# A change to a kernel

A Trainium2 kernel in raw Bass for eight cores. Each change is traced through the code before it is run; then its result is given, and at the end why.

## The inputs

From the reference program:

~~~python
kernel_name = 'mk_vit_tower_d4_tok_img256_r4_aff801'
~~~

The reference program's inputs, by name, type and shape, before any split over the cores:

~~~text
x: float32 [8, 64, 128, 64]
L0_tok_W: float32 [64, 1152]
L0_attn_Wq: float32 [64, 64]
L0_attn_bq: float32 [64]
L0_attn_Wk: float32 [64, 64]
L0_attn_bk: float32 [64]
L0_attn_Wv: float32 [64, 64]
L0_attn_bv: float32 [64]
L0_attn_Wo: float32 [64, 64]
L0_attn_bo: float32 [64]
L0_attn_shift_logits: float32 [4, 4]
L0_attn_alibi_slope: float32 [4]
L0_ffn_router_w: float32 [8, 64]
L0_ffn_w1: float32 [8, 64, 64]
L0_ffn_b1: float32 [8, 64]
L0_ffn_w2: float32 [8, 64, 64]
L0_ffn_b2: float32 [8, 64]
L1_attn_Wq: float32 [64, 64]
L1_attn_Wk: float32 [64, 64]
L1_attn_Wv: float32 [64, 64]
L1_attn_Wm: float32 [64, 64]
L1_attn_W1: float32 [128, 128]
L1_attn_W2: float32 [128, 64]
L1_attn_g1: float32 [64]
L1_attn_b1: float32 [64]
L1_attn_g2: float32 [64]
L1_attn_b2: float32 [64]
L1_ffn_Wg: float32 [8, 64]
L1_ffn_bg: float32 [8]
L1_ffn_W1: float32 [8, 256, 64]
L1_ffn_b1: float32 [8, 256]
L1_ffn_W2: float32 [8, 64, 256]
L1_ffn_b2: float32 [8, 64]
L2_attn_Wq: float32 [64, 64]
L2_attn_Wk: float32 [64, 64]
L2_ffn_Wg: float32 [64, 8]
L2_ffn_bg: float32 [8]
L2_ffn_W1: float32 [8, 64, 256]
L2_ffn_b1: float32 [8, 256]
L2_ffn_W2: float32 [8, 256, 64]
L2_ffn_b2: float32 [8, 64]
L3_attn_Wk: float32 [64, 64]
L3_attn_Wv: float32 [64, 64]
L3_attn_Wr: float32 [64, 64]
L3_attn_Wo: float32 [64, 64]
L3_attn_Wk_ffn: float32 [64, 256]
L3_attn_Wv_ffn: float32 [256, 64]
L3_attn_Wr_ffn: float32 [64, 64]
L3_attn_g1: float32 [64]
L3_attn_b1: float32 [64]
L3_attn_g2: float32 [64]
L3_attn_b2: float32 [64]
L3_attn_spatial_decay: float32 [64]
L3_attn_spatial_first: float32 [64]
L3_ffn_W1: float32 [64, 256]
L3_ffn_b1: float32 [256]
L3_ffn_Wg: float32 [256, 8]
L3_ffn_bg: float32 [8]
L3_ffn_Wd: float32 [8, 256, 64]
L3_ffn_bd: float32 [8, 64]
~~~

## The kernel

This version passes the check below. Parts that the changes do not touch are left out, as marked.

~~~python
import math
import numpy as np
import concourse.bass as bass
from concourse import mybir
from contextlib import ExitStack
F32 = mybir.dt.float32
U32 = mybir.dt.uint32
FR = mybir.dt.float32r
ALU = mybir.AluOpType
ACT = mybir.ActivationFunctionType
AX = mybir.AxisListType.X
B = 1
# ... lines 13 to 25 left out
H0, DH0 = 4, 16
# ... lines 27 to 30 left out
NQ = L // QB
# ... lines 32 to 38 left out
IMAGES = {
# ... lines 40 to 49 left out
    "attn3": [("wk", 128), ("wv", 128), ("wr", 128), ("wo", C), ("wkf", HID), ("wvf", 2 * C), ("wrf", C),
              ("g1", 1), ("b1", 1), ("g2", 1), ("b2", 1), ("decay", 1), ("first", 1)],
# ... lines 52 to 59 left out
class Memory:
    def __init__(self, nc, ctx):
# ... lines 62 to 83 left out
        self.pairs = [ctx.enter_context(nc.psum_tensor(f"banks{k}", [128, 1024], F32)) for k in range(4)]
        self.bank = [self.pairs[k // 2][:, 512 * (k % 2):512 * (k % 2) + 512] for k in range(8)]
    def sb(self, name, shape, dt=F32):
        return self.ctx.enter_context(self.nc.sbuf_tensor(name, shape, dt))
class Room:
# ... lines 89 to 94 left out
    def take(self, name, shape, dt=F32):
        rows, *dims = shape
        n = math.prod(dims)
        part = self.all[0:rows, self.at:self.at + n]
# ... lines 99 to 112 left out
def layernorm_vector(nc, dve, mem, m, sems, wait_source=None, part=of_half, begun=False):
    normalise(nc, dve, mem, lambda g: part(mem.h[:, 0], g), lambda g: part(mem.xn, g), m, sems, wait_source, part,
              begun=begun)
def statistics(nc, dve, mem, source, g, m, sems, part):
    steps = sems["ln_steps"]
    bs, mv, at = part(mem.bs, g), part(mem.mv, g), 6 * m + 2 * g
    for k in range(TT // 2):
        ins = nc.vector.bn_stats(bs[:, k, :], source(g)[:, k])
    ins.then_inc(steps, 1)
    dve.wait_ge(steps, at + 1)
    for k in range(TT // 2):
        ins = nc.vector.bn_aggr(mv[:, k, :], bs[:, k, :])
    ins.then_inc(steps, 1)
def normalise(nc, dve, mem, source, out, m, sems, wait_source=None, part=of_half, doubled=False, begun=False):
# ... lines 127 to 146 left out
def layernorm_scalar(nc, act, mem, m, sems, part=of_half, scale=1.0, eps=None):
# ... lines 148 to 158 left out
def fill(nc, mem, bank, n):
    for _ in range(n):
        nc.tensor.matmul(bank[:, 0:256], mem.zeros[:, 0:128], mem.zeros[:], start=True, stop=True)
# ... lines 162 to 168 left out
    mem.open = []
# ... lines 170 to 179 left out
def weights_of(mem, stage):
    return lambda name, rows=slice(0, 128): image_part(mem, stage, name, rows)
def stage_tok(nc, mem, ctx, x, images):
# ... lines 183 to 186 left out
    S = open_sems(nc, mem, "tok", ("x_first", "x_second", "edge", "zeroed", "fold_psum", "folded",
                                   "tokens_psum", "tokens_ready", "turned", "kept"))
# ... lines 189 to 230 left out
        to, part = fold_part(1)
# ... lines 232 to 245 left out
        to, part = fold_part(0)
# ... lines 247 to 253 left out
    def on_tensor(pe):
# ... lines 255 to 263 left out
        fill(nc, mem, mem.bank[5], 5)
# ... lines 265 to 285 left out
def image_part(mem, stage, name, rows=slice(0, 128)):
    at, n = columns(stage)[0][name]
    return mem.images[stage][rows, at:at + n]
XT_SEMS = ("turned", "xt_ready")
def turn_pairs(nc, pe, tokens, mem, S, banks, part=of_half):
# ... lines 291 to 318 left out
def gate_vector(nc, dve, mem, S, gate, scores, bias, whole=False):
    lg, m8, i8, dif, ex, wtop, hot, cw = gate.lg, gate.m8, gate.i8, gate.dif, gate.ex, gate.wtop, gate.hot, gate.cw
    k = [0]
    def step(ins):
        k[0] += 1
        ins.then_inc(S["gate"], 1)
# ... lines 325 to 334 left out
    for t in range(TT):
        ins = nc.vector.max(m8[:, t, :], lg[:, t, :])
    step(ins)
    own()
    carry_wait(nc, mem)
    for t in range(TT):
        ins = nc.vector.max_index(i8[:, t, :], m8[:, t, :], lg[:, t, :])
    step(ins)
    if gate.top2:
# ... lines 344 to 354 left out
        ins = nc.vector.tensor_tensor(cw[:], hot[:, 0], hot[:, 1], ALU.add)
        if whole:
            ins.then_inc(S["weights_ready"], 1)
            return
        step(ins)
# ... lines 360 to 412 left out
def stage_moe0(nc, mem, ctx, stage, before):
# ... lines 414 to 422 left out
    S = open_sems(nc, mem, stage, LN_SEMS + XT_SEMS + GATE_SEMS + (
        "hidden", "hid_ready", "cwt_zeroed", "cwt_psum", "cwt_ready", "spread_psum", "weighed", "ot_psum", "ot_ready", "out_psum",
        "h_plus_xn", "kept"))
    HB, SC, T = mem.pairs[0:2], mem.bank[4:6], mem.bank[6:8]
    CB = (mem.pairs[2], mem.pairs[0], mem.pairs[1], mem.pairs[3])
# ... lines 428 to 432 left out
    def on_vector(dve):
# ... lines 434 to 438 left out
        for p in range(PAIRS):
            dve.wait_ge(S["hid_ready"], p + 1)
            dve.wait_ge(S["spread_psum"], p + 1)
            nc.vector.tensor_tensor(hid[:, p], hid[:, p], CB[p][:], ALU.mult).then_inc(S["weighed"], 1)
# ... lines 443 to 461 left out
    def on_tensor(pe):
        pe.wait_ge(mem.loaded[stage], 16)
        fill(nc, mem, mem.bank[0], 11)
# ... lines 465 to 467 left out
        for p in range(PAIRS):
            if p >= 2:
                pe.wait_ge(S["hid_ready"], p - 1)
                fill(nc, mem, HB[p % 2], 1)
            first_layer(nc, pe, w("w1"), xt, p, HB[p % 2]).then_inc(S["hidden"], 1)
        turn_gates(nc, pe, S, gate, mem, T)
        fill(nc, mem, SC[1], 2)
        pe.wait_ge(S["cwt_ready"], 2)
        pe.wait_ge(S["hid_ready"], PAIRS)
        for p in range(PAIRS):
            spread_gates(nc, pe, mem, cwt, p, CB[p]).then_inc(S["spread_psum"], 1)
# ... lines 479 to 493 left out
def stage_moe_wide(nc, mem, ctx, stage, before):
    PAIRS, CHUNKS, UNITS, RING = E // 2, 2 * E, E, 6
    LAST = PAIRS - 1
# ... lines 497 to 505 left out
    S = open_sems(nc, mem, stage, LN_SEMS + XT_SEMS + GATE_SEMS + (
        "hidden", "hid_ready", "half_experts", "experts", "ys_ready", "y_turned", "weighed", "added", "summed", "kept"))
    HB, SC, T = mem.pairs[0:2], mem.bank[4:6], mem.bank[6:8]
    Y, YT = mem.pairs[2], mem.pairs[3]
# ... lines 510 to 521 left out
        mem.begin[stage] = begin
# ... lines 523 to 530 left out
        layernorm_vector(nc, dve, mem, 0, S, input_ready(dve, before), begun=begun)
# ... lines 532 to 586 left out
    def on_tensor(pe):
        fill(nc, mem, mem.bank[4], 19 if relu else 7)
# ... lines 589 to 631 left out
        first, second = UNITS - 2, UNITS - 1
# ... lines 633 to 637 left out
        half_unit(first, 0)
        half_unit(second, 0).then_inc(S["experts"], 1)
        half_unit(first, 1)
# ... lines 641 to 647 left out
def stage_moe3(nc, mem, ctx, stage, before, out):
# ... lines 649 to 658 left out
    S = open_sems(nc, mem, stage, LN_SEMS + XT_SEMS + GATE_SEMS + (
        "hidden", "hid_ready", "experts", "weighed", "summed", "parted", "folding", "folded", "cwt_psum", "cwt_ready", "bias_psum", "h_plus_bias", "kept"))
    HB, SC, T = mem.pairs[0:2], mem.bank[4], mem.bank[6:8]
    Y = (mem.bank[5], *mem.bank[0:4])
# ... lines 663 to 667 left out
    mem.begin[stage] = begin
# ... lines 669 to 677 left out
    def store(queue, r, half):
        rows = slice(64 * half, 64 * half + 64)
        queue.dma_start(out[0].rearrange("(v k s r) c -> r s v k c", k=4, s=2, r=2)[r, half],
                        of_parity(mem.h[rows, 0], r)).then_inc(mem.stored, 16)
# ... lines 682 to 729 left out
    def on_scalar(act):
# ... lines 731 to 742 left out
        for n, j in enumerate(BY_SCALAR):
# ... lines 744 to 746 left out
            for e in range(E):
                ins = nc.scalar.activation(parts[:, n % 2, e], Y[j % 5][:, C * e:C * e + C], ACT.Copy,
                                           scale=gate.cw[:, j, e:e + 1])
            ins.then_inc(S["parted"], 1)
        act.wait_ge(S["kept"], 2)
        store(act, 1, 1)
    def on_tensor(pe):
        fill(nc, mem, mem.bank[7], 8)
# ... lines 755 to 758 left out
        def score():
            fill(nc, mem, CT, 2)
# ... lines 761 to 792 left out
def stage_attn2(nc, mem, ctx, stage, before):
# ... lines 794 to 803 left out
    part = sb("part", [128, 2, 128])
    S = open_sems(nc, mem, stage, LN_SEMS + XT_SEMS + (
        "projected", "q_even", "q_odd", "k_ready", "scored", "topped", "exped", "p_turned", "pt_ready", "mixed",
        "part_ready", "gathered", "recip", "added"))
# ... lines 808 to 817 left out
    mem.begin[stage] = begin
    def on_pool(pool):
        pass
    def on_vector(dve):
# ... lines 822 to 825 left out
        def maximum(u):
            dve.wait_ge(S["scored"], u + 1)
            nc.vector.tensor_reduce(top[:, u:u + 1], SC[u % 2][:], AX, ALU.max, negate=True).then_inc(S["topped"], 1)
# ... lines 829 to 837 left out
        for u in range(TT + 3):
            if u < TT:
                maximum(u)
# ... lines 841 to 875 left out
    def on_tensor(pe):
        fill(nc, mem, TQ[0], 9)
# ... lines 878 to 886 left out
        def score(u):
# ... lines 888 to 892 left out
            for half in range(2):
                rows = rows_of(half)
                last = nc.tensor.matmul(SC[u % 2][:, cols(half)], qs[rows, at:at + 128], ks[rows], start=True, stop=True)
# ... lines 896 to 914 left out
        def gather(u):
            pe.wait_ge(S["part_ready"], u + 1)
            nc.tensor.matmul(TQ[u % 2][:, 128:128 + C], part[:, u % 2], image_part(mem, "moe0", "fold"),
                             start=True, stop=True).then_inc(S["gathered"], 1)
        score(0)
        for u in range(TT + 3):
# ... lines 921 to 924 left out
            if 3 <= u <= TT:
                gather(u - 3)
            if 2 <= u <= TT + 1:
                mix(u - 2)
            if u > TT:
                gather(u - 3)
    return Stage((S["added"], 4, 8), on_pool, on_vector, on_scalar, on_tensor)
def stage_attn1(nc, mem, ctx, stage, before):
# ... lines 933 to 944 left out
    S = open_sems(nc, mem, stage, LN_SEMS + XT_SEMS + (
        "ones", "relu", "q_psum", "q_parts", "q_feat", "kv_psum", "k_parts", "k_feat", "v_ready", "kv_sum", "kvm_ready",
# ... lines 947 to 1011 left out
    def on_scalar(act):
# ... lines 1013 to 1022 left out
        act.wait_ge(S["q_psum"], 1)
# ... lines 1024 to 1035 left out
    def on_tensor(pe):
        def tile(k):
            return slice(128 * k, 128 * k + 128)
        fill(nc, mem, UP[1], 6)
# ... lines 1040 to 1049 left out
        last.then_inc(S["q_psum"], 1)
# ... lines 1051 to 1058 left out
        fill(nc, mem, UP[1], 2)
# ... lines 1060 to 1066 left out
        fill(nc, mem, UP[1], 5)
# ... lines 1068 to 1078 left out
        fill(nc, mem, UP[1], 7)
# ... lines 1080 to 1090 left out
        fill(nc, mem, KV[0], 1)
# ... lines 1092 to 1098 left out
class Attn0:
    def __init__(self, mem, ctx):
# ... lines 1101 to 1112 left out
        self.qd = sb("qd", [128, NQ, H0, QB])
# ... lines 1114 to 1118 left out
def attn0_zero(nc, pool, mem):
# ... lines 1120 to 1124 left out
    nc.gpsimd.memset(own.qd[:], 0.0).then_inc(zeroed, 1)
# ... lines 1126 to 1128 left out
    for n, first in enumerate(SHIFTS):
        last = SHIFTS[n + 1] if n < 3 else L
        pool.wait_ge(zeroed, 6 + n)
        nc.gpsimd.memset(own.xs[C:C + 1, first:last], n + 1.0).then_inc(zeroed, 1)
    for n, (part, block_at) in enumerate(((64, NQ - 2), (32, NQ - 1), (64, NQ - 1))):
# ... lines 1134 to 1155 left out
    dve.wait_ge(steps, 7)
    nc.vector.reciprocal(own.wrec[:], own.ws[:, 0:1]).then_inc(steps, 1)
    nc.vector.tensor_copy(own.kt[:, 0:SMAX], w("left"))
    nc.vector.tensor_copy(own.kt[:, SMAX + L:LP], w("right"))
    dve.wait_ge(mem.loaded["ident"], 16)
    nc.vector.tensor_copy(own.ident[:], mem.ident[:])
    dve.wait_ge(steps, 8)
    nc.vector.tensor_scalar(own.ratio[:], own.ws[:], own.wrec[:], None, ALU.mult)
def attn0_setup_scalar(nc, act, mem):
    own = mem.attn0
    act.wait_ge(own.steps, 3)
    nc.scalar.activation(own.setup[:, 0], image_part(mem, "attn0", "shift"), ACT.Exp, bias=own.smax[:]
                         ).then_inc(own.exped, 1)
    nc.scalar.activation(own.setup[:, 1], image_part(mem, "attn0", "svals"), ACT.Exp, scale=own.nslope[:]
                         ).then_inc(own.exped, 1)
def stage_attn0(nc, mem, ctx, stage, before):
    sb = lambda n, s, d=F32: ctx.enter_context(nc.sbuf_tensor(f"{stage}_{n}", s, d))
    w = weights_of(mem, stage)
    own = mem.attn0
    CUT = L // 2 + WINDOW
    xp, xs, bq, ratio, qd, kt, vw, ctx_t, cn = (own.xp, own.xs, own.bq, own.ratio, own.qd, own.kt, own.vw, own.ctx_t,
                                                own.cn)
    twice = sb("twice", [128, TT, 2, C])
    near, far = sb("near", [C, CUT + 8]), sb("far", [C, L - CUT + 8])
    top = sb("top", [128, 2, 4])
    e = sb("e", [128, 2, 4, SW])
    p = sb("p", [128, 2, 4, KW])
    pt = sb("pt", [KW, 2, 512])
    rec = sb("rec", [128, 2, 4])
    sel = sb("sel", [128, 2, 4, QB])
    S = open_sems(nc, mem, stage, LN_SEMS + (
        "turned", "xp_even", "xp_odd", "near_ready", "far_ready", "xs_near", "xs_far", "q_psum", "k_psum", "q_first", "q_low", "q_second", "k_first",
        "k_second", "v_psum", "v_scalar", "v_vector", "scored", "topped", "exped", "mixing", "mixed", "in_window",
        "p_turned", "pt_ready", "pt_masked", "valued", "rec_ready", "sel_ready", "cn_ready", "cn_second", "ctx_psum", "ctx_ready",
        "out_psum", "added"))
    TB = mem.bank[0:2]
    SB = mem.bank[2:4]
    PB = mem.bank[4:6]
    CB = mem.bank[6:8]
    VB = (CB[0], CB[1], TB[0], TB[1])
    NG = NQ // 4
    LAST = NG - 1
    def tokens_of(buffer, half):
        return buffer[:, SMAX:SMAX + L].rearrange("c (v s n) -> c s n v", s=2, n=8)[:, half]
    def by_patch(bank):
        return bank.rearrange("c (n v) -> c n v", n=8)
    def sums(n):
        return CB[n % 2][:, 0:4 * (C + 1)].rearrange("p (b c) -> p b c", c=C + 1)
    def head_rows(hd):
        return slice(QB * hd, QB * hd + QB)
    def quarter(bank, part):
        return bank[:, 256 * part:256 * part + 256].rearrange("c (b q) -> c b q", q=QB)
    def value_part(m):
        return vw[:, 8 * m:8 * m + 8, 0:C], VB[m][0:KW, :].rearrange("p (b c) -> p b c", c=C)
    def on_pool(pool):
        pool.wait_ge(S["xp_odd"], 1)
        pool.wait_ge(S["xp_even"], 1)
        nc.gpsimd.tensor_tensor(near[:], xp[0:C, 4:CUT + 12], xp[0:C, 0:CUT + 8], ALU.add).then_inc(S["near_ready"], 1)
        pool.wait_ge(S["near_ready"], 1)
        nc.gpsimd.tensor_tensor(xs[0:C, 0:CUT], near[:, 8:8 + CUT], near[:, 0:CUT], ALU.add).then_inc(S["xs_near"], 1)
        nc.gpsimd.tensor_tensor(far[:], xp[0:C, CUT + 4:L + 12], xp[0:C, CUT:L + 8], ALU.add).then_inc(S["far_ready"], 1)
        pool.wait_ge(S["far_ready"], 1)
        nc.gpsimd.tensor_tensor(xs[0:C, CUT:L], far[:, 8:8 + L - CUT], far[:, 0:L - CUT], ALU.add).then_inc(S["xs_far"], 1)
        def keep_window(n):
            pool.wait_ge(S["mixed"], n + 1)
            nc.gpsimd.tensor_tensor(p[:, n % 2], p[:, n % 2], w("keep").unsqueeze(1).to_broadcast([128, 4, KW]),
                                    ALU.mult).then_inc(S["in_window"], 1)
        def scale_selection(n):
            pool.wait_ge(S["rec_ready"], n + 1)
            if n >= 2:
                pool.wait_ge(S["ctx_psum"], n - 1)
            nc.gpsimd.tensor_tensor(sel[:, n % 2], w("selq").unsqueeze(1).to_broadcast([128, 4, QB]),
                                    per_tile(rec[:, n % 2], QB), ALU.mult).then_inc(S["sel_ready"], 1)
        for n in range(NG + 3):
            if n < LAST:
                keep_window(n)
            if n >= 3:
                scale_selection(n - 3)
    def on_vector(dve):
        normalise(nc, dve, mem, lambda g: of_half(mem.h[:, 0], g), lambda g: of_half(twice, g), 0, S,
# ... lines 1236 to 1246 stand in the diff
            dve.wait_ge(S["scored"], n + 1)
            nc.vector.tensor_reduce(top[:, n % 2], SB[n % 2][:, 0:4 * SW].rearrange("p (b c) -> p b c", c=SW), AX,
                                    ALU.max, negate=True).then_inc(S["topped"], 1)
        def mix(n):
            dve.wait_ge(S["exped"], 4 * n + 4)
            if n >= 2:
                dve.wait_ge(S["p_turned"], n - 1)
            for k in range(1, 4):
                at = SMAX - SHIFTS[k]
                if k == 1:
                    so_far = e[:, n % 2, :, SMAX:SMAX + KW]
                else:
                    dve.wait_ge(S["mixing"], 2 * n + k - 1)
                    so_far = p[:, n % 2]
                nc.vector.scalar_tensor_tensor(p[:, n % 2], e[:, n % 2, :, at:at + KW], ratio[:, k:k + 1], so_far, ALU.mult,
                                               ALU.add).then_inc(S["mixing" if k < 3 else "mixed"], 1)
        def divide(n):
            dve.wait_ge(S["valued"], n + 1)
# ... lines 1265 to 1272 stand in the diff
        maximum(0)
# ... lines 1274 to 1279 stand in the diff
                nc.vector.tensor_copy(to, part).then_inc(S["v_vector"], 1)
            if 0 <= n - 4 < LAST - 2:
                divide(n - 4)
            if n - 1 < NG:
                mix(n - 1)
            if n == NG:
                divide(LAST - 2)
                dve.wait_ge(S["p_turned"], NG)
                dve.wait_ge(S["valued"], LAST - 1)
                nc.vector.tensor_tensor(pt[:, LAST % 2].rearrange("p (g q) -> p g q", q=QB),
                                        PB[LAST % 2][0:KW].rearrange("p (g q) -> p g q", q=QB),
                                        w("keept")[0:KW].unsqueeze(1).to_broadcast([KW, 16, QB]), ALU.mult
                                        ).then_inc(S["pt_masked"], 1)
            if n - 4 >= LAST - 1:
                divide(n - 4)
        dve.wait_ge(S["rec_ready"], NG)
        dve.wait_ge(S["ctx_psum"], LAST - 1)
        for hd in range(H0 // 2, H0):
            rows, cols = head_rows(hd), slice(DH0 * hd, DH0 * hd + DH0)
            ins = nc.vector.tensor_copy(cn[rows, LAST % 2, :, cols], sums(LAST)[rows, :, cols])
        ins.then_inc(S["cn_second"], 1)
        dve.wait_ge(S["out_psum"], 1)
        for g in range(2):
            half = of_half(mem.h[:, 0], g)
            nc.vector.tensor_tensor(half, half, SB[0][:, 256 * g:256 * g + 256].rearrange("p (t c) -> p t c", c=C), ALU.add
                                    ).then_inc(S["added"], 1)
    def on_scalar(act):
        act.wait_ge(own.zeroed, 13)
        layernorm_scalar(nc, act, mem, 0, S)
        table_of(nc, mem, ACT.Exp)
        act.wait_ge(S["turned"], 1)
        nc.scalar.activation(tokens_of(xp, 0), by_patch(TB[0]), ACT.Copy).then_inc(S["xp_even"], 1)
        def queries(u, heads, ready):
            act.wait_ge(S["q_psum"], u // 2 + 1)
            for hd in range(heads):
                rows = head_rows(hd)
# ... lines 1316 to 1322 stand in the diff
        def values(m):
            to, part = value_part(m)
            act.wait_ge(S["v_psum"], m + 1)
            nc.scalar.activation(to, part, ACT.Copy).then_inc(S["v_scalar"], 1)
        def exponentials(n):
            act.wait_ge(S["topped"], n + 1)
            if n >= 2:
                act.wait_ge(S["mixed"], n - 1)
            for k in range(4):
                nc.scalar.activation(e[:, n % 2, k, :], SB[n % 2][:, SW * k:SW * k + SW], ACT.Exp,
                                     bias=top[:, n % 2, k:k + 1]).then_inc(S["exped"], 1)
        def weights(n):
            act.wait_ge(S["p_turned"], n + 1)
            if n >= 2:
                act.wait_ge(S["valued"], n - 1)
            nc.scalar.activation(pt[:, n % 2], PB[n % 2][0:KW], ACT.Copy).then_inc(S["pt_ready"], 1)
        def own_heads(n):
            act.wait_ge(S["rec_ready"], n + 1)
            if n >= 2:
                act.wait_ge(S["ctx_psum"], n - 1)
            for hd in range(H0 if n < LAST else H0 // 2):
                rows, cols = head_rows(hd), slice(DH0 * hd, DH0 * hd + DH0)
                ins = nc.scalar.activation(cn[rows, n % 2, :, cols], sums(n)[rows, :, cols], ACT.Copy)
            ins.then_inc(S["cn_ready"], 1)
        def context(half):
            act.wait_ge(S["ctx_psum"], 4 * half + 4)
            nc.scalar.activation(
                ctx_t[0:C, :].rearrange("c (r m v) -> c r m v", r=2, m=8)[:, :, :, 32 * half:32 * half + 32],
                TB[half][0:C, :].rearrange("c (v m r) -> c r m v", m=8, r=2), ACT.Copy).then_inc(S["ctx_ready"], 1)
        for n in range(NG + 4):
            if n < NG:
                exponentials(n)
            if n == 1:
                values(0)
                values(1)
# ... lines 1358 to 1371 stand in the diff
        context(1)
    def on_tensor(pe):
        pe.wait_ge(mem.loaded[stage], 16)
        pe.wait_ge(mem.loaded["pos"], 16)
        for half in range(2):
            nc.tensor.matmul(PB[half], w("pos_row", slice(0, 1)), mem.pos[:, 512 * half:512 * half + 512],
                             start=True, stop=False)
        fill(nc, mem, SB[0], 6)
        for half in range(2):
            pe.wait_ge(S["xn_ready"], half + 1)
            places = TB[half].rearrange("c (q p r v) -> c q r p v", q=2, p=2, r=2)
            for i in range(TT // 2):
                last = nc.tensor.transpose(places[:, i // 2, i % 2],
                                           twice[:, 4 * half + i].rearrange("p a c -> p (a c)"), mem.ident[:])
            last.then_inc(S["turned"], 1)
        fill(nc, mem, SB[0], 3)
        pe.wait_ge(S["xp_even"], 1)
        pe.wait_ge(S["xp_odd"], 1)
        def product(bank, name, rows, half, start, ready):
            cols = slice(SMAX + 512 * half, SMAX + 512 * half + 512)
            nc.tensor.matmul(bank, w(name, rows), xp[rows, cols], start=start, stop=True).then_inc(ready, 1)
        product(TB[0], "wq", rows_of(0), 0, True, S["q_psum"])
        product(PB[0], "wk", rows_of(1), 0, False, S["k_psum"])
        product(PB[1], "wk", rows_of(1), 1, False, S["k_psum"])
        product(TB[1], "wq", rows_of(0), 1, True, S["q_psum"])
        def values(m):
            for b in range(8 * m, 8 * m + 8):
                last = nc.tensor.matmul(VB[m][0:KW, C * (b % 8):C * (b % 8) + C], xs[:, QB * b:QB * b + KW],
                                        w("wv", slice(0, C + 1)), start=True, stop=True)
            last.then_inc(S["v_psum"], 1)
        def score(n):
            if n >= 2:
                pe.wait_ge(S["exped"], 4 * (n - 1))
# ... lines 1405 to 1410 stand in the diff
                             start=True, stop=False)
            for k in range(4):
                b = 4 * n + k
                last = nc.tensor.matmul(SB[n % 2][:, SW * k:SW * k + SW],
                                        qd[:, b].rearrange("p h q -> p (h q)"), kt[:, QB * b:QB * b + SW],
                                        start=False, stop=(k == 3))
            last.then_inc(S["scored"], 1)
        def turn(n):
            if n < LAST:
                pe.wait_ge(S["in_window"], n + 1)
            else:
                pe.wait_ge(S["mixed"], n + 1)
            if n >= 2:
                pe.wait_ge(S["pt_ready"], n - 1)
            for k in range(4):
                last = nc.tensor.transpose(PB[n % 2][0:KW, 128 * k:128 * k + 128], p[:, n % 2, k, :], mem.ident[:])
            last.then_inc(S["p_turned"], 1)
        def value(n):
            if n < LAST:
                pe.wait_ge(S["pt_ready"], n + 1)
            else:
                pe.wait_ge(S["pt_masked"], 1)
            if n >= 2:
                pe.wait_ge(S["cn_ready"], n - 1)
            else:
                pe.wait_ge(S["v_scalar"], n + 1)
            if n == 4:
                pe.wait_ge(S["v_scalar"], 3)
            if n == 6:
                pe.wait_ge(S["v_vector"], 1)
            for k in range(4):
                last = nc.tensor.matmul(CB[n % 2][:, (C + 1) * k:(C + 1) * k + C + 1],
                                        pt[:, n % 2, 128 * k:128 * k + 128], vw[:, 4 * n + k, :],
                                        start=True, stop=True)
            last.then_inc(S["valued"], 1)
        def gather(n):
            pe.wait_ge(S["cn_ready"], n + 1)
            if n == LAST:
                pe.wait_ge(S["cn_second"], 1)
            pe.wait_ge(S["sel_ready"], n + 1)
            if n == 0:
                pe.wait_ge(S["v_scalar"], 3)
            if n == 4:
                pe.wait_ge(S["v_vector"], 1)
            for k in range(4):
                at = 128 * (n % 4) + QB * k
                last = nc.tensor.matmul(TB[n // 4][0:C, at:at + QB], cn[:, n % 2, k, :], sel[:, n % 2, k],
                                        start=True, stop=True)
            last.then_inc(S["ctx_psum"], 1)
        pe.wait_ge(S["k_first"], 1)
        score(0)
        score(1)
        pe.wait_ge(S["xs_near"], 1)
        values(0)
        score(2)
        values(1)
        score(3)
        pe.wait_ge(S["xs_far"], 1)
        values(2)
        turn(0)
        for n in range(3, NG):
            turn(n - 2)
            if n + 1 < NG:
# ... lines 1474 to 1486 stand in the diff
        value(LAST - 1)
        gather(5)
        value(LAST)
        fill(nc, mem, SB[0], 1)
        gather(LAST - 1)
        fill(nc, mem, SB[0], 1)
        gather(LAST)
        fill(nc, mem, SB[0], 2)
        pe.wait_ge(S["ctx_ready"], 2)
        for u in range(TT):
            at = 512 * (u % 2) + 128 * (u // 2)
            last = nc.tensor.matmul(SB[0][:, C * u:C * u + C], ctx_t[:, at:at + 128], w("wo", slice(0, C + 1)),
                                    start=True, stop=True)
        last.then_inc(S["out_psum"], 1)
    return Stage((S["added"], 1, 2), on_pool, on_vector, on_scalar, on_tensor)
def stage_attn3(nc, mem, ctx, stage, before):
    first_half, second_half = slice(0, C), slice(C, 128)
    sb = mem.attn_room.clear()
    w = weights_of(mem, stage)
    x0, z, x1 = sb("x0", [128, TT, C]), sb("z", [128, TT, C]), sb("x1", [128, TT, C])
    ve0, rs0 = sb("ve0", [128, TT]), sb("rs0", [128, TT])
    ht = sb("ht", [128, HALF])
    wu, wrow = sb("wu", [128, 2]), sb("wrow", [128, HALF])
    o, p, q = (sb(n, [128, HALF + 1]) for n in ("o", "p", "q"))
    a1, e1, a2, e2, top, ev, num, den, sr = (
        sb(n, [128, HALF]) for n in ("a1", "e1", "a2", "e2", "top", "ev", "num", "den", "sr"))
    sy = sb("sy", [128, HALF])
    h2 = sb("h2", [128, HALF])
    relu, kk = sb("relu", [128, 4, HALF]), sb("kk", [128, 2, L])
    th, gated = sb("th", [128, 2, TT // 2, C]), sb("gated", [128, TT, C])
    S = open_sems(nc, mem, stage, LN_SEMS + (
        "consts", "x0_var", "x0_rstd", "x0_ready", "turned", "ht_ready", "kvr", "wkv", "logs", "exps", "sr_ready",
        "sy_ready", "x1_psum", "x1_ready", "turned2", "h2_ready", "up", "relu_ready", "kk_ready", "gate_psum",
        "th_ready", "down", "h_plus_x1", "gated", "kept"))
    ZT = mem.bank[0:2]
    K, VALUE, R = mem.bank[2:5]
    X1 = mem.bank[0:2]
    GATE = mem.bank[0:2]
    DOWN = (mem.bank[2], mem.bank[3])
    ZT2 = mem.bank[2:4]
    UP = mem.bank[4:8]
    def in_halves(t, half, r):
        return t[C * half:C * half + C].rearrange("c (v m two) -> c two m v", m=8, two=2)[:, r]
    def bank_half(bank, half, rows):
        return bank_mv(bank[rows])[:, :, V // 2 * half:V // 2 * (half + 1)]
    def by_tile(bank):
        return bank.rearrange("p (t c) -> p t c", c=C)
    def begin(dve):
        input_ready(dve, before)(0)
        statistics(nc, dve, mem, lambda g: of_parity(mem.h[:, 0], g), 0, 0, S, of_parity)
    mem.begin[stage] = begin
    def on_pool(pool):
        pass
        pool.wait_ge(S["ln_steps"], 4)
        nc.gpsimd.tensor_tensor(ve0[:], mem.mv[:, :, 1], mem.eps[:], ALU.add).then_inc(S["x0_var"], 1)
        pool.wait_ge(S["x0_var"], 1)
        nc.gpsimd.tensor_tensor(rs0[:], ve0[:], mem.halves[:], ALU.pow).then_inc(S["x0_rstd"], 1)
        pool.wait_ge(S["x1_ready"], 2)
        nc.gpsimd.tensor_tensor(mem.h[:, 0], mem.h[:, 0], x1[:], ALU.add).then_inc(S["h_plus_x1"], 1)
    def on_vector(dve):
        normalise(nc, dve, mem, lambda r: of_parity(mem.h[:, 0], r), lambda r: of_parity(z, r), 0, S,
                  input_ready(dve, before), of_parity, begun=True)
        nc.vector.memset(o[first_half, 0:1], -1e38)
        nc.vector.memset(p[first_half, 0:1], 0.0)
        nc.vector.memset(q[first_half, 0:1], 0.0)
        nc.vector.tensor_scalar(wu[:, 0:1], w("decay"), 1.0 / L, None, ALU.mult)
        nc.vector.tensor_scalar(wu[:, 1:2], w("first"), 1.0 / L, None, ALU.mult).then_inc(S["consts"], 1)
        dve.wait_ge(S["consts"], 1)
        nc.vector.tensor_copy(wrow[:], wu[:, 0:1].to_broadcast([128, HALF])).then_inc(S["consts"], 1)
        dve.wait_ge(S["turned"], 2)
        for half in range(2):
            nc.vector.tensor_scalar(in_halves(ht, half, 1), bank_half(ZT[1], half, first_half), w("g1")[first_half],
                                    w("b1")[first_half], ALU.mult, ALU.add).then_inc(S["ht_ready"], 1)
        dve.wait_ge(S["x0_rstd"], 1)
        nc.vector.tensor_tensor(x0[:], mem.xc[:], per_tile(rs0[:]), ALU.mult).then_inc(S["x0_ready"], 1)
        done = [0]
        def step(ins):
            done[0] += 1
            ins.then_inc(S["wkv"], 1)
            return done[0]
        ahead, behind = slice(0, HALF), slice(1, HALF + 1)
        def scan(state, half, decay, add, first, op0, op1):
            rows = slice(C * half, C * half + C)
            return step(nc.vector.tensor_tensor_scan(state[rows, behind], decay[rows], add[rows],
                                                     state[rows, 0:1] if half else first, op0, op1))
# ... lines 1572 to 1618 left out
        for r in range(2):
            for half in range(2):
                ins = nc.vector.scalar_tensor_tensor(
                    bank_half(sy, half, rows_of(r)), in_halves(sr, half, r), 1.0,
                    in_halves(num, half, r), ALU.add, ALU.mult)
            ins.then_inc(S["sy_ready"], 1)
# ... lines 1625 to 1672 left out
    def on_tensor(pe):
        def columns_of(u):
            return slice(C * u, C * u + C)
        for r in range(2):
            if r == 0:
                fill(nc, mem, K, 9)
# ... lines 1679 to 1682 left out
        fill(nc, mem, UP[3], 3)
        pe.wait_ge(S["ht_ready"], 4)
        for bank, name in ((K, "wk"), (VALUE, "wv"), (R, "wr")):
            nc.tensor.matmul(bank, w(name), ht[:], start=True, stop=True).then_inc(S["kvr"], 1)
        fill(nc, mem, UP[3], 43)
# ... lines 1688 to 1693 left out
        fill(nc, mem, UP[3], 11)
# ... lines 1695 to 1700 left out
        fill(nc, mem, UP[3], 1)
# ... lines 1702 to 1712 left out
        fill(nc, mem, DOWN[0], 3)
# ... lines 1714 to 1723 left out
        mem = Memory(nc, ctx)
# ... lines 1725 to 1785 left out
def weight_images(a):
# ... lines 1787 to 1791 left out
    def both(image, name, value, c0=0):
# ... lines 1793 to 1855 left out
    for name, key in (("g1", "g1"), ("b1", "b1"), ("g2", "g2"), ("b2", "b2"), ("decay", "spatial_decay"),
                      ("first", "spatial_first")):
        both("attn3", name, np.asarray(a["L3_attn_" + key]).reshape(C, 1))
    def spread(m):
        out = np.zeros((128, m.shape[1]), np.float32)
        for h in range(H0):
# ... lines 1862 to 1871 left out
    for h in range(H0):
# ... lines 1873 to 1908 left out
~~~

## The check

Each version is built for the chip and then run in the instruction-level simulator with its race detector on. The run must end, and the outputs must be finite and agree with the reference within bounds. A version can fail by a data race, a semaphore race, a deadlock, NaN or inf, wrong values, a read of memory that it has not written, or a refusal by the build. The simulator fills memory that was never written with NaN and refuses most reads of bytes that still belong to an earlier tile.

## Change 1, to the kernel above

~~~diff
--- before.py
+++ after.py
@@ -1236,11 +1236,11 @@
                   input_ready(dve, before), doubled=True)
         dve.wait_ge(S["turned"], 2)
         nc.vector.tensor_copy(tokens_of(xp, 1), by_patch(TB[1])).then_inc(S["xp_odd"], 1)
-        def queries(part):
-            dve.wait_ge(S["q_psum"], 1)
-            for hd in range(H0 // 2, H0):
+        def queries(u, first):
+            dve.wait_ge(S["q_psum"], u // 2 + 1)
+            for hd in range(first, H0):
                 rows = head_rows(hd)
-                ins = nc.vector.tensor_scalar(qd[rows, 8 * part:8 * part + 8, hd, :], quarter(TB[0], part)[rows],
+                ins = nc.vector.tensor_scalar(qd[rows, 8 * u:8 * u + 8, hd, :], quarter(TB[u // 2], u % 2)[rows],
                                               DH0 ** -0.5, bq[rows, :], ALU.mult, ALU.add)
             ins.then_inc(S["q_low"], 1)
         def maximum(n):
@@ -1265,8 +1265,8 @@
             if n >= 2:
                 dve.wait_ge(S["sel_ready"], n - 1)
             nc.vector.reciprocal(rec[:, n % 2], sums(n)[:, :, C]).then_inc(S["rec_ready"], 1)
-        queries(0)
-        queries(1)
+        queries(0, 1)
+        queries(1, 2)
         dve.wait_ge(S["k_psum"], 2)
         nc.vector.tensor_scalar(kt[:, SMAX + 512:SMAX + 1024], PB[1], w("bk"), None, ALU.add
                                 ).then_inc(S["k_second"], 1)
@@ -1274,6 +1274,8 @@
         for n in range(1, NG + 4):
             if n < NG:
                 maximum(n)
+            if n == 4:
+                queries(3, 2)
             if n == 6:
                 to, part = value_part(3)
                 dve.wait_ge(S["v_psum"], 4)
@@ -1316,7 +1318,7 @@
                 ins = nc.scalar.activation(qd[rows, 8 * u:8 * u + 8, hd, :], quarter(TB[u // 2], u % 2)[rows], ACT.Identity,
                                            bias=bq[rows, :], scale=DH0 ** -0.5)
             ins.then_inc(ready, 1)
-        queries(0, H0 // 2, S["q_first"])
+        queries(0, 1, S["q_first"])
         act.wait_ge(S["k_psum"], 1)
         nc.scalar.activation(kt[:, SMAX:SMAX + 512], PB[0], ACT.Identity, bias=w("bk")).then_inc(S["k_first"], 1)
         queries(1, H0 // 2, S["q_first"])
@@ -1358,14 +1360,15 @@
             if n == 2:
                 queries(2, H0, S["q_second"])
             if n == 4:
-                queries(3, H0, S["q_second"])
+                weights(1)
             if n >= 4:
                 own_heads(n - 4)
-            if n in (3, 4, 5):
-                weights(n - 3)
+            if n == 4:
+                queries(3, H0 // 2, S["q_second"])
             if n == 3:
+                weights(0)
                 values(2)
-            if 5 <= n < NG + 1:
+            if 4 <= n < NG + 1:
                 weights(n - 2)
             if n == NG:
                 context(0)
@@ -1405,6 +1408,8 @@
             pe.wait_ge(S["q_first" if n < 4 else "q_second"], n // 2 % 2 + 1)
             if n < 4:
                 pe.wait_ge(S["q_low"], n // 2 + 1)
+            if n == 6:
+                pe.wait_ge(S["q_low"], 3)
             if n == 3:
                 pe.wait_ge(S["k_second"], 1)
             nc.tensor.matmul(SB[n % 2][:, 0:4 * SW], own.ident[:], own.pen[:].unsqueeze(1).to_broadcast([128, 4, SW]),
@@ -1474,13 +1479,17 @@
                 score(n + 1)
             if n == 5:
                 pe.wait_ge(S["q_second"], 2)
+                pe.wait_ge(S["q_low"], 3)
                 values(3)
+            if n == 4:
+                pe.wait_ge(S["v_scalar"], 2)
+                fill(nc, mem, CB[1], 2)
             value(n - 3)
             if n >= 5:
                 gather(n - 5)
-        gather(3)
         fill(nc, mem, PB[0], 1)
         turn(LAST - 1)
+        gather(3)
         value(LAST - 2)
         gather(4)
         turn(LAST)
~~~

### Trace

1. The diff, in order.
 - Vector `queries(u, first)`: reads `TB[u // 2]`, writes `qd` rows from head `first` up, increments `q_low`.
 - Vector calls: `queries(0, 1)`, `queries(1, 2)`, and a new `queries(3, 2)` at n == 4.
 - Scalar: `queries(0, 1, ...)` now takes head 0 only.
 - Scalar loop: `weights(1)` moves ahead of `own_heads`, `queries(3, H0 // 2)` follows it, `weights(2)` moves to n == 4.
 - `score(6)`: new wait `q_low` 3.
 - Tensor loop: new wait `q_low` 3 before `values(3)`, and at n == 4 a wait `v_scalar` 2 and a fill of `CB[1]`.
 - Tensor tail: `gather(3)` moves behind the `PB[0]` fill and `turn(LAST - 1)`.

2. Sizes. `quarter` takes 256 columns for 8 blocks, so QB = 32. Products cover 1024 tokens, so NQ = 32, NG = 8, LAST = 7. `head_rows(hd)` is one 32-partition quadrant per head.

3. Coverage of `qd`.
 - u = 0: scalar writes head 0, vector heads 1 to 3.
 - u = 1: scalar writes 0 and 1, vector 2 and 3.
 - u = 2: scalar writes all four.
 - u = 3: scalar writes 0 and 1, vector 2 and 3.
 - Every head is written once, with the same scale and bias. Rows do not overlap, and a single operand from PSUM is legal for Vector.

4. Are the scores guarded?
 - score(0) waits `q_first` 1 and `q_low` 1; score(2) waits 2 and 2.
 - score(4) waits `q_second` 1, which covers u = 2.
 - score(6) waits `q_second` 2 and `q_low` 3; score(7) follows it on the same queue.
 - `q_low` is raised only by Vector, three times in order, so each threshold has one meaning.

5. `TB[1]`, readers. Could vector `queries(3, 2)` read quadrants 2 and 3 while scalar `queries(2, H0)` is reading them? Vector first runs `maximum(4)`, which waits `scored` 5. score(4) waited `q_second` 1, the end of u = 2. For u = 3 the engines use disjoint quadrants. Then `values(3)` overwrites `TB[1]` only after `q_second` 2 and `q_low` 3. This bank is ordered.

6. `TB[0]`, readers.
 - Vector: `dve.wait_ge(S["q_psum"], u // 2 + 1)`, so value 1, then heads 1, 2, 3 of part 0, then heads 2, 3 of part 1.
 - Scalar: `q_psum` 1, head 0 of part 0; `k_psum` 1; the `PB[0]` activation; then `queries(1, H0 // 2, S["q_first"])`, heads 0 and 1 of part 1.
 - Does anything order vector's head 1 of part 0 (partitions 32-63, columns 0-255) against scalar's head 1 of part 1 (partitions 32-63, columns 256-511)? `q_psum` and `k_psum` both come from Tensor products, neither of which waits for Vector. Scalar does not wait `q_low`, and Vector does not wait `q_first` before its part-0 reads.
 - Before the change Vector used only quadrants 2 and 3 here and Scalar only 0 and 1. The pair on quadrant 1 is new and unordered.

7. Does a read against a read matter? The Trainium skill's PSUM page states that ScalarE and VectorE on one bank and quadrant at the same time collide, reads against reads included, even at disjoint columns. `own_heads` shows the same discipline: it copies raw `sums(n)` and uses no reciprocal, yet waits `rec_ready`, so its read falls behind Vector's read of that bank. The last group is split by quadrants instead. In likely timing, Vector's head 1 comes first and Scalar has head 0, a 512-column copy and another head before it, so an actual overlap is improbable. The order is still given by durations alone.

8. New fill of `CB[1]`. `VB[1]` is `CB[1]`; scalar `values(1)` must have read it. The wait `v_scalar` 2 covers that, and value(1) then overwrites the columns with `start=True`. `sums(1)` does not exist yet. Closed.

9. Moved `PB[0]` fill. Its last reader is scalar `weights(4)`. Previously gather(3), through `cn_ready` 4, ordered it. Now value(4) in the n = 7 trip waits `pt_ready` 5 before the fill, which is that read's completion. turn(6) then rewrites the bank. Closed.

10. Scalar `weights` order: n = 3 gives 0; n = 4 gives 1 and 2; then 3, 4, 5, 6. Seven increments in index order, so `pt_ready` keeps its meaning. weights(2) waits `p_turned` 3 and `valued` 1, so `pt[0]` is free.

11. Could the new order hang?
 - n = 4: weights(1) needs turn(1), already run before score(4). own_heads(0) needs divide(0), which needs value(0) and `pt_ready` 1, set at n = 3. weights(2) needs turn(2), which needs mix(2) and `pt_ready` 1.
 - Vector n = 6: score(6) needs exponentials(4), `q_second` 2 and `q_low` 3, none of which needs that trip.
 - Tail: turn(6) needs `in_window` 7 and `pt_ready` 5. gather(3) needs own_heads(3) and `sel_ready` 4, and Vector's divide(3) lies behind neither. value(5) needs `pt_ready` 6 and `cn_ready` 4; gather(4) needs own_heads(4), after divide(4) and `ctx_psum` 3. `context(0)` waits `ctx_psum` 4, which gather(3) supplies. No cycle.

12. Weighing. The values, counts, fills and progress hold. What remains is the unordered pair on `TB[0]`, quadrant 1: vector `queries(0, 1)` head 1 against scalar `queries(1, H0 // 2)` head 1. It is possible rather than certain as a physical overlap, but no semaphore closes it, so an ordering check on PSUM banks should meet it first. The doubt is whether the detector reports two reads that do not coincide in simulated time. The forecast is a PSUM bank conflict.

Verdict before the run: it fails with a data race (chance of passing: 39 in 100).

### Result

The version failed with a data race.

~~~text
PsumBankConflict: PSUM bank conflict (core 0): Activation READ(banks0) and the earlier DVE READ(banks0) both use PSUM bank 0, partitions 32-63, and nothing orders them: the earlier instruction is DVE instruction #41 and engine Activation is only synchronized with DVE instructions through #40.
Prior Instruction I-219 : DVE TensorScalarPtr wait:S[attn0_q_psum]>=1 out=[dt.float32@attn0_qd_set+131104:[[4096, 32], [128, 8], [1, 32]]] in=[dt.float32@banks0_set+32768:[[1024, 32], [1, 256]], 0.25, dt.float32@attn0_bq_set+32:[[1, 32], [1, 1]]] op0=AluOpType.mult reverse0=False op1=AluOpType.add reverse1=False apply_transpose=False is_tensor_scalar_addr=False is_scalar_tensor_tensor=False is_tensor_tensor_scan=False negate_second_output=False 
Current Instruction I-459 : ACT Activation out=[dt.float32@attn0_qd_set+132128:[[4096, 32], [128, 8], [1, 32]]] in=[dt.float32@banks0_set+33024:[[1024, 32], [1, 256]], dt.float32@attn0_bq_set+32:[[1, 32], [1, 1]], 0.25, 0] func=ActivationFunctionType.Identity  update:S[attn0_q_first]++1
~~~

## Trying a fix

Step 6 found it: I-219 is DVE instruction #41, vector `queries(0, 1)` head 1; I-459 is scalar `queries(1, H0 // 2, S["q_first"])` head 1. Both read bank 0, partitions 32-63, and Activation is synchronized with DVE only through #40. Scalar must wait for `q_low` 1.

~~~diff
--- before.py
+++ after.py
@@ -1322,4 +1322,5 @@
         act.wait_ge(S["k_psum"], 1)
         nc.scalar.activation(kt[:, SMAX:SMAX + 512], PB[0], ACT.Identity, bias=w("bk")).then_inc(S["k_first"], 1)
+        act.wait_ge(S["q_low"], 1)
         queries(1, H0 // 2, S["q_first"])
         def values(m):
~~~

The count `q_low` 1 rises on the last part-0 head, behind head 1 on the Vector queue, so scalar's quadrant-1 read now follows it. Vector's part-1 reads stay in quadrants 2 and 3. Vector needs only `q_psum` 1, so no cycle forms, and Tensor already waits on the same count. The remaining risk is a fault hidden later in the reordered loop or tail; the traced counts there hold, which makes a pass likely. Chance of passing: 90 in 100.

The patched version passed the check.

The pass confirms that `q_low` 1 orders the pair and that the simulator finds no further fault; the patched version was not run on a chip. The patch cures the fault. It gives up a possible overlap: Scalar's head 0 of part 1 waits too, though only head 1 shares a quadrant; the wait could stand between them. "Scalar must wait" is too strong: giving Vector head 1 of part 1 as well would also do, since Scalar would then read only quadrant 0 in both parts.

## Why change 1 failed

The deciding rule is in the Trainium skill's PSUM page and in the message: two engines on one bank and quadrant must be ordered, even for two reads of different columns. Before the change, in both parts of `TB[0]`, Vector took heads 2 and 3 and Scalar heads 0 and 1, so these reads used separate quadrants.

On a chip, overlapping reads raise an error and can return wrong data. Whether these two would overlap there is not run; only instruction durations keep them apart.

The trace in hindsight. The forecast was right. Step 6 decided it by comparing heads across the two parts of `TB[0]` instead of within one part, and step 7 supplied the rule for two reads. One sentence of step 6 is false: the products do wait for Vector, because the Tensor queue waits for `xp_odd` 1 before them. Vector raises that count in the copy just before its queries, so the wait orders nothing that Vector issues later; this fits the message, which has Activation synchronized through #40 and not #41. Step 7's "an actual overlap is improbable" rests on estimated durations and stays untested. On step 12's doubt, the message gives the missing order as its ground and prints no times, so the detector does report two unordered reads, but the result does not show whether they coincided in simulated time. The fill, wait counts and tail order that steps 8 to 11 closed remain in the patched version, whose pass supports them in the simulator.

To carry over. When a change moves work between Scalar and Vector on one PSUM bank, list the 32-partition quadrants that each engine touches over all column parts of the bank, and look for a chain of waits that orders any access by one engine against any access by the other in the same quadrant, reads included.
